# A change to a kernel

A Trainium2 kernel in Tile for eight cores. Each change is traced through the code before it is run; then its result is given, and at the end why.

## The inputs

From the reference program:

~~~python
kernel_name = 'mk_macaron_d2_jaxref_r8_ed6a13'
~~~

The reference program's inputs, by name, type and shape, before any split over the cores:

~~~text
L0_attn_x: bfloat16 [4, 256, 256]
L0_attn_Wq: bfloat16 [2048, 256]
L0_attn_Wk: bfloat16 [512, 256]
L0_attn_Wv: bfloat16 [512, 256]
L0_attn_Wo: bfloat16 [256, 2048]
L0_ffn_w_gate_up: bfloat16 [2048, 256]
L0_ffn_w_down: bfloat16 [256, 1024]
L1_attn_W_qkv: bfloat16 [768, 256]
L1_attn_W_o: bfloat16 [256, 256]
L1_ffn_gate_w: bfloat16 [8, 256]
L1_ffn_w_gate: bfloat16 [8, 256, 176]
L1_ffn_w_up: bfloat16 [8, 256, 176]
L1_ffn_w_down: bfloat16 [8, 176, 256]
L1_ffn_sw_gate: bfloat16 [256, 704]
L1_ffn_sw_up: bfloat16 [256, 704]
L1_ffn_sw_down: bfloat16 [704, 256]
L1_ffn_shared_gate_w: bfloat16 [256, 1]
~~~

## The kernel

This version passes the check below.

~~~python
import numpy as np
import ml_dtypes
from concourse import bass, mybir
from concourse.libnrt import PhysicalAddress
from concourse.replica_groups import get_dma_mask_from_physical, logical_to_physical_core_id
F32 = mybir.dt.float32
BF = mybir.dt.bfloat16
FH = mybir.dt.float16
FR = mybir.dt.float32r
ALU = mybir.AluOpType
ACT = mybir.ActivationFunctionType
AX = mybir.AxisListType
NEG = -1.0e30
TOK = ("core_a", "core_b")
def input_shard_spec():
    return {
        "L0_attn_x": (TOK, "hbm", None),
        "L0_ffn_w_down": (None, "hbm"),
        "L0_attn_Wq": ("hbm", None),
        "L0_attn_Wk": ("hbm", None),
        "L0_attn_Wv": ("hbm", None),
        "L0_attn_Wo": (None, "hbm"),
        "L1_attn_W_o": (None, "hbm"),
    }
def _tables():
    inv0 = 1.0 / 10000.0 ** (np.arange(0, 128, 2, dtype=np.float32) / 128)
    inv1 = 1.0 / 10000.0 ** (np.arange(0, 16, 2, dtype=np.float32) / 16)
    ident = np.eye(128, dtype=np.float32)
    perm0 = np.zeros((128, 128), np.float32)
    for m in range(128):
        if m < 64:
            perm0[m + 64, m] = -1.0
        else:
            perm0[m - 64, m] = 1.0
    perm1 = np.zeros((128, 128), np.float32)
    for m in range(128):
        if m % 2 == 0:
            perm1[m + 1, m] = -1.0
        else:
            perm1[m - 1, m] = 1.0
    rowm = np.zeros((128, 8), np.float32)
    for p in range(128):
        rowm[p, p // 16] = 1.0
    i = np.arange(128)[:, None]
    j = np.arange(128)[None, :]
    tri = np.where(j <= i, 0.0, NEG).astype(np.float32)
    zero = np.zeros((128, 128), np.float32)
    halves = []
    tabs = []
    for half in range(2):
        pos = np.arange(128, dtype=np.float32) + 128 * half
        f0 = np.repeat(inv0, 2)[:, None] * pos[None, :]
        f1 = np.tile(np.repeat(inv1, 2), 8)[:, None] * pos[None, :]
        m0 = tri if half == 0 else zero
        m1 = np.full((128, 128), NEG, np.float32) if half == 0 else zero
        halves.append(np.concatenate(
            [m0, tri, m1], axis=1))
        sp0 = np.roll(np.sin(f0), 64, axis=0)
        tabs.append(np.concatenate([np.cos(f0), sp0, np.cos(f1), np.sin(f1)], axis=1))
    masks = np.concatenate(halves).astype(ml_dtypes.bfloat16)
    tabs = np.concatenate(tabs).astype(np.float32)
    stat = np.concatenate([ident, perm1], axis=1).astype(np.float16)
    statf = np.concatenate([ident, perm0, np.ones((128, 128), np.float32)], axis=1).astype(np.float32)
    return masks, tabs, stat, statf, rowm, ident.astype(ml_dtypes.bfloat16)
def _peer(arm, r):
    lg = arm.logical - arm.logical % 8 + r
    ph = logical_to_physical_core_id(lg, 0, trn_type="TRN2")
    return PhysicalAddress.from_phys(ph), get_dma_mask_from_physical(arm.pa.phys, ph)
def kernel(tc, ins, outs):
    nc = tc.nc
    out = outs[0]
    POOL = mybir.EngineType.Pool
    mask_np, tab_np, stat_np, statf_np, rowm_np, identb_np = _tables()
    identb_d = nc.inline_tensor(identb_np, name="identb_tab")
    mask_d = nc.inline_tensor(mask_np, name="mask_tab")
    tab_d = nc.inline_tensor(tab_np, name="rope_tab")
    statf_d = nc.inline_tensor(statf_np, name="statf_tab")
    stat_d = nc.inline_tensor(stat_np, name="stat_tab")
    rowm_d = nc.inline_tensor(rowm_np, name="rowm_tab")
    with (
        tc.manual_schedule(engines={POOL, mybir.EngineType.SP}),
        tc.tile_pool(name="const", bufs=1) as cp,
        tc.tile_pool(name="wts", bufs=1) as wp,
        tc.tile_pool(name="work", bufs=2) as sp,
        tc.tile_pool(name="small", bufs=4) as mp,
        tc.tile_pool(name="ps", bufs=1, space=bass.MemoryType.PSUM) as pp,
    ):
        def psA(name="A"):
            return pp.tile([128, 512], F32, name=name, tag="A", bufs=4)
        def psB(name="B", dt=F32):
            return pp.tile([128, 512 if dt == F32 else 1024], dt, name=name, tag="B", bufs=3)
        def psC(name="C"):
            return pp.tile([128, 512], F32, name=name, tag="C", bufs=1)
        stat = cp.tile([128, 256], FH, name="stat")
        statf = cp.tile([128, 384], F32, name="statf")
        permr = cp.tile([128, 256], FR, name="permr")
        identb = cp.tile([128, 128], BF, name="identb")
        xin = cp.tile([128, 256], BF, name="xin")
        masks = cp.tile([128, 3 * 128], BF, name="masks")
        tabs = cp.tile([128, 4 * 128], F32, name="tabs")
        rowm = cp.tile([128, 8], F32, name="rowm")
        nGU = wp.tile([128, 8, 256], BF, name="nGU")
        nD = wp.tile([128, 2, 512], BF, name="nD")
        nQ = wp.tile([128, 8, 256], BF, name="nQ")
        nK = wp.tile([128, 2, 256], BF, name="nK")
        nV = wp.tile([128, 2, 256], BF, name="nV")
        nO = wp.tile([128, 2, 1024], BF, name="nO")
        nQKV1 = wp.tile([128, 3, 256], BF, name="nQKV1")
        nO1 = wp.tile([128, 2, 128], BF, name="nO1")
        nGW = wp.tile([8, 256], BF, name="nGW")
        ha = nc.scalar.partition_id() % 2
        nc.sync.dma_start(out=identb[:], in_=identb_d[:, :])
        nc.sync.dma_start(out=xin[:], in_=ins["L0_attn_x"][0])
        gu = ins["L0_ffn_w_gate_up"]
        half = nc.sync.partition_id() % 2
        nc.scalar.dma_start(out=nGU[:, 0:4], in_=gu[bass.ds(ha * 512, 512), :].rearrange("(b p) h -> p b h", p=128))
        nc.sync.dma_start(out=nGU[:, 4:8],
                          in_=gu[bass.ds(half * 512 + 1024, 512), :].rearrange("(b p) h -> p b h", p=128))
        nc.sync.dma_start(out=stat[:], in_=stat_d[:, :])
        nc.sync.dma_start(out=nD[:], in_=ins["L0_ffn_w_down"].rearrange("(b p) i -> p b i", p=128))
        nc.sync.dma_start(out=nK[:], in_=ins["L0_attn_Wk"].rearrange("(b p) h -> p b h", p=128))
        nc.sync.dma_start(out=nV[:], in_=ins["L0_attn_Wv"].rearrange("(b p) h -> p b h", p=128))
        nc.sync.dma_start(out=nQ[:], in_=ins["L0_attn_Wq"].rearrange("(b p) h -> p b h", p=128))
        def touch(dst, src):
            nc.vector.tensor_copy(dst, src)
        def load2():
            nc.sync.dma_start(out=statf[:], in_=statf_d[:, :])
            nc.sync.dma_start(out=tabs[:], in_=tab_d[bass.ds(half * 128, 128), :])
            nc.sync.dma_start(out=masks[:], in_=mask_d[bass.ds(half * 128, 128), :])
        def load2b():
            nc.sync.dma_start(out=nO[:], in_=ins["L0_attn_Wo"].rearrange("(b p) i -> p b i", p=128))
            for i in range(3):
                nc.sync.dma_start(out=nQKV1[:, i, :], in_=ins["L1_attn_W_qkv"][bass.ds(half * 128 + i * 256, 128), :])
            nc.sync.dma_start(out=nO1[:], in_=ins["L1_attn_W_o"].rearrange("(b p) h -> p b h", p=128))
            nc.sync.dma_start(out=nGW[:], in_=ins["L1_ffn_gate_w"][:, :])
            nc.sync.dma_start(out=rowm[:], in_=rowm_d[:, :])
            for k in range(2):
                nc.sync.dma_start(out=sgw[:, k, :], in_=ins["L1_ffn_shared_gate_w"][k * 128:(k + 1) * 128, :])
        wG = wp.tile([128, 2, 2112], BF, name="wG")
        wU = wp.tile([128, 2, 2112], BF, name="wU")
        wD = wp.tile([128, 17, 256], BF, name="wD")
        wR = wp.tile([128, 2, 9], BF, name="wR")
        sgw = wp.tile([128, 2, 1], BF, name="sgw")
        def load3(t, rn, sn):
            for k in range(2):
                nc.sync.dma_start(
                    out=t[:, k, 0:1408].rearrange("p (e i) -> p e i", e=8),
                    in_=ins[rn][:, k * 128:(k + 1) * 128, :].rearrange("e p i -> p e i"))
                nc.sync.dma_start(out=t[:, k, 1408:2112], in_=ins[sn][k * 128:(k + 1) * 128, :])
        def load4():
            nc.sync.dma_start(out=wD[:, 0:11, :],
                              in_=ins["L1_ffn_w_down"].rearrange("e i h -> (e i) h").rearrange("(c p) h -> p c h", p=128))
            sd = ins["L1_ffn_sw_down"]
            nc.sync.dma_start(out=wD[:, 11:16, :], in_=sd[0:640, :].rearrange("(c p) h -> p c h", p=128))
            nc.sync.dma_start(out=wD[0:64, 16, :], in_=sd[640:704, :])
        ident = stat[:, 0:128]
        rot0 = (permr[:, 0:128], permr[:, 128:256])
        rot1 = (ident, stat[:, 128:256])
        identf = statf[:, 0:128]
        ones = statf[:, 256:384]
        tab0 = tabs[:, 0:256].rearrange("p (a t) -> p a t", a=2)
        tab1 = tabs[:, 256:512].rearrange("p (a t) -> p a t", a=2)
        mask0 = masks[:, 0:128]
        mask1 = masks[:, 128:384]
        epsm = cp.tile([128, 1], F32, name="epsm")
        nc.gpsimd.memset(epsm[:], -0.5)
        m1 = wp.tile([128, 3072], BF, name="m1")
        m2 = wp.tile([128, 3072], BF, name="m2")
        m3 = wp.tile([128, 3072], BF, name="m3")
        o1 = wp.tile([128, 3072], BF, name="o1")
        o2 = wp.tile([128, 3072], BF, name="o2")
        o3 = wp.tile([128, 3072], BF, name="o3")
        W1, W2, W3 = (m1, o1), (m2, o2), (m3, o3)
        k0o = wp.tile([128, 512], FR, name="k0o")
        v0o = wp.tile([128, 512], FH, name="v0o")
        kv1 = wp.tile([128, 528], FH, name="kv1")
        kv1o = wp.tile([128, 528], FH, name="kv1o")
        fin = wp.tile([128, 8, 256], BF, name="fin")
        nc.vector.memset(fin[:], 0.0)
        nc.gpsimd.memset(kv1[:], 1.0)
        copy_flip = [0]
        def evac(dst, src, eng=None):
            if eng is None:
                copy_flip[0] ^= 1
                eng = copy_flip[0]
            if eng:
                nc.vector.tensor_copy(dst, src)
            else:
                nc.scalar.copy(dst, src)
        def transpose_into(dst, blocks, eng=None):
            ps = psB("tps", BF)
            for i, b in enumerate(blocks):
                nc.tensor.transpose(ps[:, i * 128:(i + 1) * 128], b, identb[:])
            evac(dst, ps[:, 0:len(blocks) * 128], eng)
        def warm(src, n):
            ps = psA("warm")
            for i in range(n):
                nc.tensor.matmul(ps[:], lhsT=ident, rhs=src, start=True, stop=True)
        def preload(fn, after):
            t = mp.tile([128, 1], F32, name="pre")
            nc.scalar.activation(t[:], after, fn)
        with tc.collective(
            replica_groups=[list(range(8))],
            shared_outs=[o1[:], o2[:], o3[:], k0o[:], v0o[:], kv1o[:], fin[:]],
            sems=8,
        ) as cc:
            def to_partner(mine, other, sem):
                for arm in tc.SwitchCoreId([POOL], n=128):
                    me = arm.logical % 8
                    pa, mk = _peer(arm, me ^ 1)
                    cc.remote_dma(other, mine, remote_sem=sem, pid=pa.pnc, routing_id=pa.rid, dma_engine_mask=mk)
                cc.wait_inc(sem, 16, acquire=[other])
            def prep1():
                for hk in range(2):
                    transpose_into(m1[:, hk * 1024:(hk + 1) * 1024],
                                   [nGU[:, b, hk * 128:(hk + 1) * 128] for b in range(8)])
                to_partner(m1[:, 0:2048], o1[:, 0:2048], cc.sems[0])
                transpose_into(m1[:, 2048:3072],
                               [nD[:, b, ic * 128:(ic + 1) * 128] for ic in range(4) for b in range(2)])
                to_partner(m1[:, 2048:3072], o1[:, 2048:3072], cc.sems[7])
                touch(statf[:, 0:1], m1[:, 3071:3072])
                load2()
            def prep2():
                for hk in range(2):
                    transpose_into(m2[:, hk * 1024:(hk + 1) * 1024],
                                   [nQ[:, b, hk * 128:(hk + 1) * 128] for b in range(8)])
                transpose_into(m2[:, 2048:3072],
                               [t[:, b, hk * 128:(hk + 1) * 128] for t in (nK, nV) for hk in range(2) for b in range(2)])
                to_partner(m2[:], o2[:], cc.sems[1])
                touch(nO[:, 0, 0:1], m2[:, 3071:3072])
                load2b()
            def prep3():
                for q in range(2):
                    transpose_into(m3[:, q * 1024:(q + 1) * 1024],
                                   [nO[:, b, hd * 128:(hd + 1) * 128] for hd in range(4 * q, 4 * q + 4) for b in range(2)], 0)
                transpose_into(m3[:, 2048:3072],
                               [nQKV1[:, b, hk * 128:(hk + 1) * 128] for hk in range(2) for b in range(3)]
                               + [nO1[:, b, :] for b in range(2)], 0)
                to_partner(m3[:], o3[:], cc.sems[2])
                touch(wU[:, 0, 0:1], m3[:, 3071:3072])
                load3(wU, "L1_ffn_w_up", "L1_ffn_sw_up")
                load4()
                ps = psB("gwps", BF)
                for k in range(2):
                    nc.tensor.transpose(ps[:, k * 8:(k + 1) * 8], nGW[:, k * 128:(k + 1) * 128], identb[0:8, 0:8])
                for k in range(2):
                    nc.scalar.copy(wR[:, k, 0:8], ps[:, k * 8:(k + 1) * 8])
                    nc.scalar.copy(wR[:, k, 8:9], sgw[:, k, :])
            def stats0(x):
                st = mp.tile([128, 6], F32, name="st")
                mv = mp.tile([128, 2], F32, name="mv")
                nc.vector.bn_stats(st[:], x)
                nc.vector.bn_aggr(mv[:], st[:])
                nm = mp.tile([128, 1], F32, name="nmean")
                nc.vector.tensor_scalar(nm[:], mv[:, 0:1], -1.0, None, ALU.mult)
                ve = mp.tile([128, 1], F32, name="ve")
                nc.gpsimd.tensor_scalar(ve[:], mv[:, 1:2], 1e-5, None, ALU.add)
                r = mp.tile([128, 1], F32, name="r")
                nc.gpsimd.tensor_tensor(r[:], ve[:], epsm[:], ALU.pow)
                return nm, r
            def stats(x, s):
                nm = mp.tile([128, 1], F32, name="nmean")
                nc.vector.tensor_scalar(nm[:], s[:], -1.0 / 256, None, ALU.mult)
                sq = sp.tile([128, 256], F32, name="sq")
                ss = mp.tile([128, 1], F32, name="ss2")
                nc.scalar.activation(sq[:], x, ACT.Square, bias=nm[:], accum_out=ss[:])
                ve = mp.tile([128, 1], F32, name="ve")
                nc.gpsimd.tensor_scalar(ve[:], ss[:], 1.0 / 256, 1e-5, ALU.mult, ALU.add)
                r = mp.tile([128, 1], F32, name="r")
                nc.gpsimd.tensor_tensor(r[:], ve[:], epsm[:], ALU.pow)
                return nm, r
            def residual(ps, c, x):
                xn = sp.tile([128, 256], F32, name="xres", bufs=3)
                s = mp.tile([128, 1], F32, name="xsum")
                nc.vector.scalar_tensor_tensor(xn[:], ps, c, x, ALU.mult, ALU.add, accum_out=s[:])
                return xn, s
            def transposed(xb, lo=None):
                ps = psB("xps", FH)
                srcs = [xb] if lo is None else [xb, lo]
                for i, t in enumerate(srcs):
                    for k in range(2):
                        nc.tensor.transpose(ps[:, (2 * i + k) * 128:(2 * i + k + 1) * 128],
                                            t[:, k * 128:(k + 1) * 128], ident)
                n = 2 * len(srcs)
                xT = sp.tile([128, n, 128], FH, name="xT%d" % n)
                nc.vector.tensor_copy(xT[:].rearrange("p k t -> p (k t)"), ps[:, 0:n * 128])
                return xT
            def centred(x, nm, split=False):
                xb = sp.tile([128, 256], FH, name="xb")
                nc.vector.tensor_scalar(xb[:], x, nm[:], None, ALU.add)
                if not split:
                    return xb, None
                xl = sp.tile([128, 256], FH, name="xl")
                nc.vector.scalar_tensor_tensor(xl[:], x, nm[:], xb[:], ALU.add, ALU.subtract)
                return xb, xl
            def ffn_head(x, nm, r):
                xb, _ = centred(x, nm)
                D = sp.tile([128, 128], FH, name="Dx")
                nc.vector.tensor_scalar(D[:], ident, r[:], None, ALU.mult)
                px = psB("xps")
                for k in range(2):
                    nc.tensor.matmul(px[:, k * 128:(k + 1) * 128], lhsT=xb[:, k * 128:(k + 1) * 128], rhs=D[:],
                                     start=True, stop=True)
                xT = sp.tile([128, 2, 128], FH, name="xTf")
                nc.vector.tensor_copy(xT[:].rearrange("p k t -> p (k t)"), px[:, 0:256])
                return xT
            def ffn(x, xT, exp_next, mid=None):
                ps_o = psC("ffo")
                hT = sp.tile([128, 8, 128], FH, name="hT")
                for q in range(2):
                    if q == 1 and mid is not None:
                        mid()
                    w = W1[q]
                    ps = [psA("ffg"), psA("ffu")]
                    for u in range(2):
                        for c in range(4):
                            for k in range(2):
                                o = k * 1024 + u * 512 + c * 128
                                nc.tensor.matmul(ps[u][:, c * 128:(c + 1) * 128], lhsT=w[:, o:o + 128],
                                                 rhs=xT[:, k, :], start=(k == 0), stop=(k == 1))
                    sg = sp.tile([128, 512], FH, name="sg")
                    nc.scalar.activation(sg[:], ps[0][:], ACT.Silu)
                    nc.vector.tensor_tensor(hT[:, 4 * q:4 * q + 4, :].rearrange("p c t -> p (c t)"),
                                            ps[1][:], sg[:], ALU.mult)
                if exp_next:
                    preload(ACT.Exp, sg[:, 0:1])
                for ic in range(8):
                    nc.tensor.matmul(ps_o[:, 0:256], lhsT=hT[:, ic, :],
                                     rhs=W1[ic // 4][:, 2048 + (ic % 4) * 256:2048 + (ic % 4 + 1) * 256],
                                     start=(ic == 0), stop=(ic == 7))
                warm(hT[:, 4:8, :].rearrange("p c t -> p (c t)"), 6)
                return residual(ps_o[:, 0:256], 0.5, x)
            def rope_tables(r, tab):
                D = sp.tile([128, 128], F32, name="Dr")
                nc.vector.tensor_scalar(D[:], identf, r[:], None, ALU.mult)
                ps = psB("rb")
                nc.tensor.matmul(ps[:, 0:128], lhsT=ones, rhs=D[:], start=True, stop=True)
                cs = sp.tile([128, 2, 128], F32, name="cs")
                nc.vector.tensor_tensor(cs[:], tab, ps[:, 0:128].unsqueeze(1).to_broadcast([128, 2, 128]), ALU.mult)
                return cs
            def rope(dst, ps, cs, rot, scale, n, dt):
                t = sp.tile([128, 2, n, 128], dt, name="rt%d" % n)
                p3 = ps.rearrange("p (n t) -> p n t", n=n)
                for a in range(2):
                    nc.vector.tensor_tensor(t[:, a], p3, cs[:, a, :].unsqueeze(1).to_broadcast([128, n, 128]), ALU.mult)
                pr = psB("rot")
                for a in range(2):
                    nc.tensor.matmul(pr[:, 0:n * 128], lhsT=rot[a], rhs=t[:, a].rearrange("p n t -> p (n t)"),
                                     start=(a == 0), stop=(a == 1))
                nc.scalar.activation(dst, pr[:, 0:n * 128], ACT.Copy, scale=scale)
            def attn0(x, nm, r):
                nc.scalar.copy(permr[:], statf[:, 0:256])
                xT = transposed(*centred(x, nm, True))
                cs = rope_tables(r, tab0)
                kT = sp.tile([128, 512], FR, name="k0", bufs=1)
                vv = sp.tile([128, 512], FH, name="v0", bufs=1)
                ps = psA("k0")
                for g in range(4):
                    for k in range(4):
                        o = 2048 + (k % 2) * 256 + (g % 2) * 128
                        nc.tensor.matmul(ps[:, g * 128:(g + 1) * 128], lhsT=W2[g // 2][:, o:o + 128], rhs=xT[:, k, :],
                                         start=(k == 0), stop=(k == 3))
                rope(kT[:], ps[:], cs, rot0, 1.0, 4, FR)
                to_partner(kT[:], k0o[:], cc.sems[3])
                ps = psA("v0")
                for s in range(2):
                    for k in range(2):
                        o = 2560 + k * 256
                        nc.tensor.matmul(ps[:, s * 256:(s + 1) * 256], lhsT=xT[:, k, :],
                                         rhs=W2[s][:, o:o + 256], start=(k == 0), stop=(k == 1))
                nc.scalar.activation(vv[:], ps[:], ACT.Copy, scale=r[:])
                to_partner(vv[:], v0o[:], cc.sems[6])
                touch(wG[:, 0, 0:2], vv[:, 0:2])
                touch(wG[:, 0, 0:2], kT[:, 0:2])
                load3(wG, "L1_ffn_w_gate", "L1_ffn_sw_gate")
                qT = [sp.tile([128, 4, 128], FR, name="qT%d" % i, bufs=1) for i in range(4)]
                def project(c4):
                    pq = psA("q0")
                    for c in range(4):
                        h = 4 * c4 + c
                        for k in range(4):
                            o = (k % 2) * 1024 + (h % 8) * 128
                            nc.tensor.matmul(pq[:, c * 128:(c + 1) * 128], lhsT=W2[h // 8][:, o:o + 128],
                                             rhs=xT[:, k, :], start=(k == 0), stop=(k == 3))
                    rope(qT[c4][:].rearrange("p c t -> p (c t)"), pq[:], cs, rot0, float(128 ** -0.5), 4, FR)
                ps_o = psC("ao")
                def unit(u):
                    g = u // 2
                    go = (g + 2) % 4
                    S = psA("S")
                    s4 = S[:].rearrange("p (h b k) -> p h b k", h=2, b=2)
                    for hh in range(2):
                        h = 2 * u + hh
                        q = qT[h // 4][:, h % 4, :]
                        o = hh * 256
                        nc.tensor.matmul(S[:, o:o + 128], lhsT=q, rhs=kT[:, g * 128:(g + 1) * 128],
                                         start=True, stop=True)
                        nc.tensor.matmul(S[:, o + 128:o + 256], lhsT=q, rhs=k0o[:, go * 128:(go + 1) * 128],
                                         start=True, stop=False)
                        nc.tensor.matmul(S[:, o + 128:o + 256], lhsT=ident, rhs=mask0, start=False, stop=True)
                    mx = mp.tile([128, 2], F32, name="mx")
                    ss = mp.tile([128, 2], F32, name="ss")
                    rs = mp.tile([128, 2], F32, name="rs")
                    P = sp.tile([128, 2, 256], FH, name="P0", bufs=3)
                    s3 = S[:].rearrange("p (h k) -> p h k", h=2)
                    nc.vector.tensor_reduce(mx[:], s3, AX.X, ALU.max, negate=True)
                    for hh in range(2):
                        nc.scalar.activation(P[:, hh, :], s3[:, hh, :], ACT.Exp, bias=mx[:, hh:hh + 1],
                                             accum_out=ss[:, hh:hh + 1])
                    nc.vector.reciprocal(rs[:], ss[:])
                    Dh = sp.tile([128, 2, 128], FH, name="Dh", bufs=3)
                    for hh in range(2):
                        nc.vector.tensor_scalar(Dh[:, hh, :], ident, rs[:, hh:hh + 1], None, ALU.mult)
                    pt = psB("pt")
                    for kb in range(2):
                        for hh in range(2):
                            nc.tensor.matmul(pt[:, kb * 256 + hh * 128:kb * 256 + (hh + 1) * 128],
                                             lhsT=P[:, hh, kb * 128:(kb + 1) * 128], rhs=Dh[:, hh, :],
                                             start=True, stop=True)
                    PT = sp.tile([128, 512], FH, name="PT0", bufs=3)
                    evac(PT[:], pt[:], u == 6)
                    ot = psB("ot")
                    nc.tensor.matmul(ot[:, 0:256], lhsT=vv[:, g * 128:(g + 1) * 128], rhs=PT[:, 0:256],
                                     start=True, stop=False)
                    nc.tensor.matmul(ot[:, 0:256], lhsT=v0o[:, go * 128:(go + 1) * 128], rhs=PT[:, 256:512],
                                     start=False, stop=True)
                    aT = sp.tile([128, 2, 128], FH, name="aT", bufs=3)
                    evac(aT[:].rearrange("p c t -> p (c t)"), ot[:, 0:256], 1)
                    for hh in range(2):
                        h = 2 * u + hh
                        nc.tensor.matmul(ps_o[:, 0:256], lhsT=aT[:, hh, :],
                                         rhs=W3[h // 8][:, (h % 8) * 256:(h % 8 + 1) * 256],
                                         start=(h == 0), stop=(h == 15))
                    if u > 4:
                        warm(P[:].rearrange("p h k -> p (h k)"), 3)
                    return PT, aT
                project(0)
                project(1)
                prep3()
                unit(0)
                unit(1)
                project(2)
                unit(2)
                unit(3)
                project(3)
                for u in range(4, 8):
                    PT, aT = unit(u)
                preload(ACT.Silu, aT[:, 1, 0:1])
                warm(PT[:], 6)
                return residual(ps_o[:, 0:256], 1.0, x)
            def attn1(x, nm, r):
                xT = transposed(centred(x, nm)[0])
                cs = rope_tables(r, tab1)
                kT, v1 = kv1[:, 0:256], kv1[:, 256:528].rearrange("p (h d) -> p h d", d=17)
                def proj(b):
                    ps = psA("qk1")
                    for c in range(2):
                        for k in range(2):
                            o = 2048 + k * 384 + b * 128
                            nc.tensor.matmul(ps[:, c * 128:(c + 1) * 128], lhsT=W3[c][:, o:o + 128], rhs=xT[:, k, :],
                                             start=(k == 0), stop=(k == 1))
                    return ps
                ps = proj(1)
                rope(kT, ps[:, 0:256], cs, rot1, 1.0, 2, FH)
                ps = psA("v1")
                for c in range(2):
                    for k in range(2):
                        o = 2048 + k * 384 + 256
                        nc.tensor.matmul(ps[:, c * 128:(c + 1) * 128], lhsT=xT[:, k, :], rhs=W3[c][:, o:o + 128],
                                         start=(k == 0), stop=(k == 1))
                nc.scalar.activation(v1[:, :, 0:16], ps[:, 0:256].rearrange("p (h d) -> p h d", d=16), ACT.Copy, scale=r[:])
                to_partner(kv1[:], kv1o[:], cc.sems[4])
                ps = proj(0)
                qT = sp.tile([128, 256], FH, name="q1T", bufs=1)
                rope(qT[:], ps[:, 0:256], cs, rot1, 0.25, 2, FH)
                qm = sp.tile([128, 8, 256], FH, name="qm", bufs=1)
                for j in range(8):
                    nc.vector.tensor_scalar(qm[:, j, :], qT[:], rowm[:, j:j + 1], None, ALU.mult)
                py = psC("y1")
                p17 = py[:, 0:272].rearrange("p (h d) -> p h d", d=17)
                pt = PT = None
                for u in range(8):
                    S = psA("S")
                    s3 = S[:].rearrange("p (h k) -> p h k", h=2)
                    for hh in range(2):
                        h = 2 * u + hh
                        c, j = h // 8, h % 8
                        o = hh * 256
                        for t, off, cc_ in ((kv1, 0, c), (kv1o, 128, 1 - c)):
                            nc.tensor.matmul(S[:, o + off:o + off + 128], lhsT=qm[:, j, c * 128:(c + 1) * 128],
                                             rhs=t[:, cc_ * 128:(cc_ + 1) * 128], start=True, stop=False)
                            nc.tensor.matmul(S[:, o + off:o + off + 128], lhsT=ident,
                                             rhs=mask1[:, off:off + 128], start=False, stop=True)
                    mx = mp.tile([128, 2], F32, name="mx")
                    P = sp.tile([128, 2, 256], FH, name="P1", bufs=3)
                    nc.vector.tensor_reduce(mx[:], s3, AX.X, ALU.max, negate=True)
                    for hh in range(2):
                        nc.scalar.activation(P[:, hh, :], s3[:, hh, :], ACT.Exp, bias=mx[:, hh:hh + 1])
                    pt = psB("pt", FH)
                    for hh in range(2):
                        for kb in range(2):
                            i = hh * 2 + kb
                            nc.tensor.transpose(pt[:, i * 128:(i + 1) * 128], P[:, hh, kb * 128:(kb + 1) * 128], ident)
                    PT = sp.tile([128, 4, 128], FH, name="PT1", bufs=3)
                    evac(PT[:].rearrange("p c t -> p (c t)"), pt[:, 0:512], u % 2 or u > 5)
                    for hh in range(2):
                        h = 2 * u + hh
                        for kb, t, ho in ((0, kv1, h), (1, kv1o, (h + 8) % 16)):
                            nc.tensor.matmul(py[:, h * 17:(h + 1) * 17], lhsT=PT[:, hh * 2 + kb, :],
                                             rhs=t[:, 256 + ho * 17:256 + (ho + 1) * 17], start=(kb == 0), stop=(kb == 1))
                preload(ACT.Silu, P[:, 1, 0:1])
                warm(PT[:].rearrange("p c t -> p (c t)"), 12)
                rsa = sp.tile([128, 16], F32, name="rsa", bufs=1)
                nc.vector.reciprocal(rsa[:], p17[:, :, 16])
                yb = sp.tile([128, 256], FH, name="yb")
                nc.vector.tensor_tensor(yb[:].rearrange("p (h d) -> p h d", h=16), p17[:, :, 0:16],
                                        rsa[:].unsqueeze(2).to_broadcast([128, 16, 16]), ALU.mult)
                yT = transposed(yb)
                ps_o = psC("a1o")
                for k in range(2):
                    nc.tensor.matmul(ps_o[:, 0:256], lhsT=yT[:, k, :], rhs=W3[k][:, 2816:3072],
                                     start=(k == 0), stop=(k == 1))
                return residual(ps_o[:, 0:256], 1.0, x)
            def moe(x, nm, r, last):
                xT = transposed(*centred(x, nm, True))
                pr = psB("rt")
                for k in range(4):
                    nc.tensor.matmul(pr[:, 0:9], lhsT=xT[:, k, :], rhs=wR[:, k % 2, :], start=(k == 0), stop=(k == 3))
                L = mp.tile([128, 9], F32, name="L")
                nc.vector.tensor_scalar(L[:], pr[:, 0:9], r[:], None, ALU.mult)
                m8 = mp.tile([128, 8], F32, name="m8")
                nc.vector.max(m8[:], L[:, 0:8])
                nb = mp.tile([128, 1], F32, name="nb")
                nc.vector.tensor_scalar(nb[:], m8[:, 0:1], m8[:, 1:2], -0.5, ALU.add, ALU.mult)
                th = mp.tile([128, 9], F32, name="th")
                nc.scalar.activation(th[:, 0:8], L[:, 0:8], ACT.Tanh, bias=nb[:])
                nc.scalar.activation(th[:, 8:9], L[:, 8:9], ACT.Tanh, scale=0.5)
                qr = mp.tile([128, 1], F32, name="qr")
                nc.vector.tensor_scalar(qr[:], r[:], 0.25, None, ALU.mult)
                cw = mp.tile([128, 9], F32, name="cw")
                nc.vector.tensor_scalar(cw[:], th[:], 1.0, qr[:], ALU.add, ALU.mult)
                nc.vector.scalar_tensor_tensor(cw[:, 0:8], L[:, 0:8], m8[:, 1:2], cw[:, 0:8], ALU.is_ge, ALU.mult)
                h = sp.tile([128, 2112], FH, name="hmoe", bufs=1)
                hT = sp.tile([128, 17, 128], FH, name="hmT", bufs=1)
                ps_o = psC("mo")
                done = [0]
                def down(upto):
                    n0, n1 = done[0], (17 if upto == 2112 else upto // 128)
                    while n0 < n1:
                        n = min(8, n1 - n0)
                        ps = psB("hT", FH)
                        full = 0
                        for i in range(n):
                            c = n0 + i
                            w = 64 if c == 16 else 128
                            nc.tensor.transpose(ps[0:w, i * 128:(i + 1) * 128], h[:, c * 128:c * 128 + w], ident)
                            full += w == 128
                        if full:
                            evac(hT[:, n0:n0 + full, :].rearrange("p c t -> p (c t)"), ps[:, 0:full * 128])
                        if full < n:
                            evac(hT[0:64, 16, :], ps[0:64, full * 128:(full + 1) * 128])
                        for i in range(n):
                            c = n0 + i
                            w = 64 if c == 16 else 128
                            nc.tensor.matmul(ps_o[:, 0:256], lhsT=hT[0:w, c, :], rhs=wD[0:w, c, :],
                                             start=(c == 0), stop=(c == 16))
                        n0 += n
                    done[0] = n0
                for j in range(6):
                    pg, pu = psA("mg"), psA("mu")
                    for w, p in ((wG, pg), (wU, pu)):
                        for k in range(2):
                            nc.tensor.matmul(p[:, 0:352], lhsT=xT[:, k, :], rhs=w[:, k, j * 352:(j + 1) * 352],
                                             start=(k == 0), stop=(k == 1))
                    sg = sp.tile([128, 352], FH, name="sgm")
                    nc.scalar.activation(sg[:], pg[:, 0:352], ACT.Silu, scale=r[:])
                    if j < 4:
                        for e in range(2):
                            nc.vector.scalar_tensor_tensor(
                                h[:, j * 352 + e * 176:j * 352 + (e + 1) * 176], pu[:, e * 176:(e + 1) * 176],
                                cw[:, 2 * j + e:2 * j + e + 1], sg[:, e * 176:(e + 1) * 176], ALU.mult, ALU.mult)
                    else:
                        nc.vector.scalar_tensor_tensor(h[:, j * 352:(j + 1) * 352], pu[:, 0:352], cw[:, 8:9], sg[:],
                                                       ALU.mult, ALU.mult)
                    if j > 0:
                        down(j * 352)
                if not last:
                    preload(ACT.Exp, sg[:, 0:1])
                down(2112)
                if not last:
                    warm(hT[:, 12:16, :].rearrange("p c t -> p (c t)"), 6)
                if last:
                    xn = sp.tile([128, 256], BF, name="xfin", bufs=1)
                    nc.vector.tensor_tensor(xn[:], ps_o[:, 0:256], x, ALU.add)
                    return xn
                return residual(ps_o[:, 0:256], 1.0, x)
            preload(ACT.Silu, epsm[:])
            nm, r = stats0(xin[:])
            xT = ffn_head(xin[:], nm, r)
            prep1()
            x1, s = ffn(xin[:], xT, True, prep2)
            nm, r = stats(x1[:], s)
            x2, s = attn0(x1[:], nm, r)
            nm, r = stats(x2[:], s)
            x3, s = ffn(x2[:], ffn_head(x2[:], nm, r), False)
            nm, r = stats(x3[:], s)
            x4, s = moe(x3[:], nm, r, False)
            nm, r = stats(x4[:], s)
            x5, s = attn1(x4[:], nm, r)
            nm, r = stats(x5[:], s)
            x6 = moe(x5[:], nm, r, True)
            for arm in tc.SwitchCoreId([POOL], n=128):
                me = arm.logical % 8
                pa, mk = _peer(arm, 0)
                cc.remote_dma(fin[:, me, :], x6[:], remote_sem=cc.sems[5], pid=pa.pnc, routing_id=pa.rid, dma_engine_mask=mk)
                if me == 0:
                    cc.wait_inc(cc.sems[5], 96, acquire=[fin[:]])
            nc.sync.dma_start(out=out.rearrange("b (h p) f -> p (b h) f", p=128), in_=fin[:])
~~~

## The check

Each version is built for the chip and then run in the instruction-level simulator with its race detector on. The run must end, and the outputs must be finite and agree with the reference within bounds. A version can fail by a data race, a semaphore race, a deadlock, NaN or inf, wrong values, a read of memory that it has not written, or a refusal by the build. The simulator fills memory that was never written with NaN and refuses most reads of bytes that still belong to an earlier tile. Tile gives a tile its slot at its first write; tiles of one tag take their slots in the order in which the code first writes them, while other ready work may be reordered; a deadlock over slots is found when the kernel is built.

## Change 1, to the kernel above

~~~diff
--- before.py
+++ after.py
@@ -192,10 +192,10 @@
             for i, b in enumerate(blocks):
                 nc.tensor.transpose(ps[:, i * 128:(i + 1) * 128], b, identb[:])
             evac(dst, ps[:, 0:len(blocks) * 128], eng)
-        def warm(src, n):
-            ps = psA("warm")
+        def warm(ps, src, n, first=False):
             for i in range(n):
-                nc.tensor.matmul(ps[:], lhsT=ident, rhs=src, start=True, stop=True)
+                nc.tensor.matmul(ps[:, 256:512], lhsT=ident, rhs=src, start=first and i == 0,
+                                 stop=True, skip_group_check=True)
         def preload(fn, after):
             t = mp.tile([128, 1], F32, name="pre")
             nc.scalar.activation(t[:], after, fn)
@@ -328,7 +328,7 @@
                     nc.tensor.matmul(ps_o[:, 0:256], lhsT=hT[:, ic, :],
                                      rhs=W1[ic // 4][:, 2048 + (ic % 4) * 256:2048 + (ic % 4 + 1) * 256],
                                      start=(ic == 0), stop=(ic == 7))
-                warm(hT[:, 4:8, :].rearrange("p c t -> p (c t)"), 6)
+                warm(ps_o, hT[:, 6:8, :].rearrange("p c t -> p (c t)"), 12)
                 return residual(ps_o[:, 0:256], 0.5, x)
             def rope_tables(r, tab):
                 D = sp.tile([128, 128], F32, name="Dr")
@@ -432,21 +432,17 @@
                                          rhs=W3[h // 8][:, (h % 8) * 256:(h % 8 + 1) * 256],
                                          start=(h == 0), stop=(h == 15))
                     if u > 4:
-                        warm(P[:].rearrange("p h k -> p (h k)"), 3)
+                        warm(ps_o, P[:, 1, :], 6)
                     return PT, aT
                 project(0)
                 project(1)
                 prep3()
-                unit(0)
-                unit(1)
                 project(2)
-                unit(2)
-                unit(3)
                 project(3)
-                for u in range(4, 8):
+                for u in range(8):
                     PT, aT = unit(u)
                 preload(ACT.Silu, aT[:, 1, 0:1])
-                warm(PT[:], 6)
+                warm(ps_o, PT[:, 256:512], 12)
                 return residual(ps_o[:, 0:256], 1.0, x)
             def attn1(x, nm, r):
                 xT = transposed(centred(x, nm)[0])
@@ -509,17 +505,18 @@
                             nc.tensor.matmul(py[:, h * 17:(h + 1) * 17], lhsT=PT[:, hh * 2 + kb, :],
                                              rhs=t[:, 256 + ho * 17:256 + (ho + 1) * 17], start=(kb == 0), stop=(kb == 1))
                 preload(ACT.Silu, P[:, 1, 0:1])
-                warm(PT[:].rearrange("p c t -> p (c t)"), 12)
                 rsa = sp.tile([128, 16], F32, name="rsa", bufs=1)
                 nc.vector.reciprocal(rsa[:], p17[:, :, 16])
                 yb = sp.tile([128, 256], FH, name="yb")
                 nc.vector.tensor_tensor(yb[:].rearrange("p (h d) -> p h d", h=16), p17[:, :, 0:16],
                                         rsa[:].unsqueeze(2).to_broadcast([128, 16, 16]), ALU.mult)
+                ps_o = psC("a1o")
+                warm(ps_o, PT[:, 2:4, :].rearrange("p c t -> p (c t)"), 12, True)
                 yT = transposed(yb)
-                ps_o = psC("a1o")
                 for k in range(2):
                     nc.tensor.matmul(ps_o[:, 0:256], lhsT=yT[:, k, :], rhs=W3[k][:, 2816:3072],
                                      start=(k == 0), stop=(k == 1))
+                warm(ps_o, yT[:].rearrange("p c t -> p (c t)"), 12)
                 return residual(ps_o[:, 0:256], 1.0, x)
             def moe(x, nm, r, last):
                 xT = transposed(*centred(x, nm, True))
@@ -588,7 +585,7 @@
                     preload(ACT.Exp, sg[:, 0:1])
                 down(2112)
                 if not last:
-                    warm(hT[:, 12:16, :].rearrange("p c t -> p (c t)"), 6)
+                    warm(ps_o, hT[:, 14:16, :].rearrange("p c t -> p (c t)"), 12)
                 if last:
                     xn = sp.tile([128, 256], BF, name="xfin", bufs=1)
                     nc.vector.tensor_tensor(xn[:], ps_o[:, 0:256], x, ALU.add)
~~~

### Trace

1. Hunks, in order.
- `warm` takes a PSUM tile `ps` and a flag. It writes `ps[:, 256:512]` with `start=first and i == 0`, `stop=True, skip_group_check=True`. The tag "A" tile named "warm" is gone.
- `ffn`: 12 matmuls of `hT[:, 6:8]` into `ps_o` (tag "C", one bank).
- `attn0`: all `project` calls precede the units; units 5, 6, 7 warm `ps_o` 6 times from `P[:, 1, :]`; 12 more use `PT[:, 256:512]`.
- `attn1`: the old warm is removed. `psC("a1o")` is made before `transposed(yb)`; 12 warms with `first=True` read `PT[:, 2:4]`, and 12 later ones read `yT`.
- `moe`: 12 warms of `hT[:, 14:16]` into `ps_o`.

2. Operand shapes. The output is fp32 [128, 256], 1 KiB in the upper half of a 2 KiB bank. `ident` is fp16 [128, 128]. `hT[:, 6:8]`, `PT[:, 2:4]`, `hT[:, 14:16]` and `yT[:]` flatten to 256 columns; `P[:, 1, :]` and `PT[:, 256:512]` have 256. All are fp16 SBUF, legal for TensorE. The shapes agree.

3. Are the sources written? In `ffn`, q=1 writes `hT[:, 4:8]`, so chunks 6 and 7 exist. In `moe`, after `down(5*352)` the count is 1760//128 = 13; `down(2112)` takes chunks 13 to 16, n=4, full=3, and evacuates `hT[:, 13:16]`. Chunks 14 and 15 are full, and the 64-partition chunk 16 is not read. `P` has both halves written by the Exp activations, `PT` by `evac`, `yT` by the copy in `transposed`. Every source is filled first.

4. Does a warm damage the accumulation in columns 0:256 of the same bank? The Trainium skill's PSUM page says a first matmul clears written-bits over the whole bank in the quadrants touched, while a later one without that flag adds or overwrites by column.
- `ffn`: ic=0 has start=True and clears all 512 columns' bits. ic=1..7 add in 0:256. Warm 0 has start=False, finds bits clear in 256:512 and overwrites; warms 1 to 11 add. Columns 0:256 are untouched.
- `attn0`: h=0 (unit 0) clears the bank. Unit 5 adds h=10, 11, then warms with start=False: the first overwrites, five add. Unit 6 adds h=12, 13 in 0:256, whose bits are still set. Unit 7 adds h=14, 15, the last with stop=True. Then 12 more warms add to the upper half. A start=True in unit 5 would have lost heads 0 to 11, but `first` defaults to False. The partial sum survives.
- `moe`: c=0 clears, c=16 ends, then 12 start=False warms. Also intact.

5. `attn1` is the one call with `first=True`. Warm 0 clears the bank and overwrites 256:512; warms 1 to 11 add. Then k=0 with start=True clears the bank again and overwrites 0:256; k=1 has start=False and adds to it. The closing `yT` warms find 256:512 clear, overwrite, then add. The opening flag is needed because the bits belong to `py`, and it comes before k=0, not between k=0 and k=1. Could the scheduler place it between? They are TensorE writes of one tensor in one bank, which Tile holds in queue order. The order k=0, k=1 is not split.

6. Can the first accumulation into the upper half read NaN or a former tile's bytes? The first write to 256:512 of each `ps_o` tile follows a bit-clearing start in that bank (ic=0, h=0, c=0, or warm 0 itself), so it overwrites. Later adds read only what the warms of the same tile wrote. Values are sums of tens of finite fp16 numbers in fp32. No unwritten data is added, and nothing reads 256:512 afterwards: `residual` takes `ps_o[:, 0:256]`.

7. Bank conflict? `residual` reads the bank on VectorE while warms on TensorE write its other half. The skill says disjoint columns of one bank and quadrant still collide. Each warm is traced before its `residual`, and Tile serializes two engines on the same bank within a tensor, so the VectorE read waits for the last warm. Within `attn0` no other engine reads `ps_o` before `residual`. In the last `moe`, `if not last` leaves the warm out. The cost is latency, and no collision follows.

8. Does `stop=True` inside the open group in unit 5 matter? The skill measures `last_mm` as having no effect on the bits. For the group bookkeeping, the warms carry `skip_group_check=True`; the printed lines do not show how it is implemented. The next `ps_o` matmul, h=12, has start=False on 0:256, whose own group was opened at h=0 and not stopped. As the flag reads, the warms stay outside that check. This leaves a small residual risk.

9. Tag "C" has one slot. In `attn1`, `a1o` gets the slot at its first write, now warm 0. That needs `py` released, whose last readers are the reciprocal of `p17[:, :, 16]` and the multiply into `yb`, both VectorE, both before the warm in code. Do those need anything behind the warm on TensorE? They need the `py` matmuls of u=0..7, already issued. `transposed(yb)` uses tag "B". No cycle. Would the old position, before `reciprocal`, have blocked? It is not used here: `psC("a1o")` stands after `yb`.

10. Other tags. Tag "A" loses the warm tiles, so fewer claims on 4 slots. `PT` of u=7 is held until the warms end; "PT1" has 3 slots and no later claimant. `P` in units 5 to 7 was already held to the end of its unit. `yT` shares tag "xT2" with the first `xT` of `attn1`, with 2 slots; no third tile in that function. Slots suffice.

11. Reordered projections. `qT` has four separate names with bufs=1, so all four live together in bytes already allocated. `project(2)` and `project(3)` use `W2[1]`, that is `o2`, whose arrival was waited for in `prep2`. Their "A" tiles are freed by `rope`'s multiplies and their "B" tiles by the activation; neither depends on a unit. Units 0 to 3 read only `qT[0]` and `qT[1]`, and unit 4 starts `qT[2]`. For u=0, h=0 and 1; u=3, h=6 and 7; u=7, h=14 and 15. All are ready.

12. Semaphores and manually scheduled engines. `project` and `unit` contain no `nc.gpsimd` or `nc.sync` line, so Pool and SP keep their order: kT on sems[3], vv on sems[6], then `prep3` on sems[2]. No wait was removed with a block. `evac` inside `unit` names its engine, so `copy_flip` parity does not move. Partner buffers `o3`, `k0o`, `v0o` are not reused.

13. Weighing. No certain fault was found. The riskiest new access is the warm inside the open `ps_o` group in unit 5: start=False there and the bank-wide clear at h=0 close it for values, and the same-bank ordering before `residual` closes the collision. What remains is the handling of the group flag. The forecast is a pass with unchanged outputs.

Verdict before the run: it passes the check (chance of passing: 88 in 100).

### Result

The version passed the check.

## Why change 1 passed

A near version read memory that it had not written, or went out of bounds:

~~~text
concourse.bass_interp.WorkerFailure: Worker process crashed during simulation: 5 (exit code 1), 6 (exit code 1), 7 (exit code 1), 8 (exit code 1)
Worker 5 raised RuntimeError: Attempt to read data for psum tensor a1o_2258 (id: 106) accessed memory that's potentially conflicting with
- y1_2051 (line 93, id: 89)
(The other workers' errors are in this exception's `raised`, and on stderr.)
~~~

From that version to this one:

~~~diff
--- before.py
+++ after.py
@@ -193,7 +193,8 @@
                 nc.tensor.transpose(ps[:, i * 128:(i + 1) * 128], b, identb[:])
             evac(dst, ps[:, 0:len(blocks) * 128], eng)
-        def warm(ps, src, n):
+        def warm(ps, src, n, first=False):
             for i in range(n):
-                nc.tensor.matmul(ps[:, 256:512], lhsT=ident, rhs=src, start=False, stop=True, skip_group_check=True)
+                nc.tensor.matmul(ps[:, 256:512], lhsT=ident, rhs=src, start=first and i == 0,
+                                 stop=True, skip_group_check=True)
         def preload(fn, after):
             t = mp.tile([128, 1], F32, name="pre")
@@ -511,5 +512,5 @@
                                         rsa[:].unsqueeze(2).to_broadcast([128, 16, 16]), ALU.mult)
                 ps_o = psC("a1o")
-                warm(ps_o, PT[:, 2:4, :].rearrange("p c t -> p (c t)"), 12)
+                warm(ps_o, PT[:, 2:4, :].rearrange("p c t -> p (c t)"), 12, True)
                 yT = transposed(yb)
                 for k in range(2):
~~~

The place most easily broken is the first warm in `attn1`. There the tile of `ps_o = psC("a1o")` gets the single "C" slot that `py` held at its first write, and that write is now `warm`'s, in columns 256:512.

`py` wrote `py[:, 0:272]`, 17 columns for each of 16 heads. Columns 256 to 271 therefore lie in the warm's range with their written-bits set by the `py` matmuls. A matmul without the start flag adds where the bit is set, as the Trainium skill's PSUM page says, so it would read the old `y1` data.

The near version had `start=False` there. Its message names `a1o` reading memory that conflicts with `y1`, which is this overlap.

Here `warm(ps_o, ..., 12, True)` makes warm 0 start with `start=first and i == 0`, so the bits are cleared over the bank and the columns overwritten. Warms 1 to 11 add to the tile's own data.

The other warms keep `first=False` safely, because a start on columns 0:256 of the same tile (`ic == 0`, `h == 0`, `c == 0`, and `k == 0` for the closing warms of `attn1`) has cleared the bank before them. A start inside `attn0`'s open group would have cleared the bits of the partial sum.

The trace in hindsight. The forecast was right, and steps 4 to 6 decided it: step 5 names `py`'s bits and the opening flag, step 6 the overwrite before any add. Step 5 did not count `py`'s 272 columns, 16 of which fall in 256:512.

Step 10's count is right: `attn1` calls `transposed` twice, which is two "xT2" tiles, and the tag is claimed nowhere else (the split calls give "xT4").

Step 11 is wrong in "whose arrival was waited for in `prep2`": the `cc.wait_inc` there only declares the count, and it is the later reads of `o2` that wait for it. Its conclusion stands, since the matmuls of `project(2)` and `project(3)` are such reads.

The pass settles step 8's doubt about `skip_group_check=True` for this build. Steps 5 and 7 rest on Tile's ordering within one tensor; the chip was not run.

To carry over. When a matmul becomes the first writer of a PSUM tile whose slot another tile used, check that it carries the start flag wherever the old tile's columns overlap, and that no such flag falls inside an open accumulation group in that bank.
